# A change to a kernel

A Trainium2 kernel in raw Bass. Each change is traced through the code before it is run; then its result is given, and at the end why.

## The inputs

The reference program's inputs, by name, type and shape:

~~~text
x: float32 [8, 128, 256]
ctx_2048: float32 [8, 128, 256]
mask_Bx1x2048_fk1: float32 [8, 1, 256]
mask_BxS2_bk0: bool [8, 128]
L0_xattn_Wq: float32 [128, 128]
L0_xattn_bq: float32 [128]
L0_xattn_Wk: float32 [128, 128]
L0_xattn_bk: float32 [128]
L0_xattn_Wv: float32 [128, 128]
L0_xattn_bv: float32 [128]
L0_ffn_gate_w: float32 [256, 8]
L0_ffn_gate_b: float32 [8]
L0_ffn_w1: float32 [8, 256, 1024]
L0_ffn_b1: float32 [8, 1024]
L0_ffn_w2: float32 [8, 1024, 256]
L0_ffn_b2: float32 [8, 256]
L1_xattn_context_lens: int32 [1]
L1_xattn_Wq: float32 [256, 256]
L1_xattn_bq: float32 [256]
L1_xattn_gq: float32 [256]
L1_xattn_Wk: float32 [256, 256]
L1_xattn_bk: float32 [256]
L1_xattn_gk: float32 [256]
L1_xattn_Wv: float32 [256, 256]
L1_xattn_bv: float32 [256]
L1_xattn_Wk_img: float32 [256, 256]
L1_xattn_bk_img: float32 [256]
L1_xattn_gk_img: float32 [256]
L1_xattn_Wv_img: float32 [256, 256]
L1_xattn_bv_img: float32 [256]
L1_xattn_Wo: float32 [256, 256]
L1_xattn_bo: float32 [256]
L1_ffn_W1: float32 [1024, 256]
L1_ffn_b1: float32 [1024]
L1_ffn_W2: float32 [256, 1024]
L1_ffn_b2: float32 [256]
L1_ffn_s_act1: float32 [1]
L1_ffn_s_act2: float32 [1]
L2_xattn_Wq: float32 [256, 2048]
L2_xattn_Wk: float32 [256, 2048]
L2_xattn_Wv: float32 [256, 2048]
L2_xattn_Wo: float32 [2048, 256]
L2_ffn_W: float32 [256, 256]
L2_ffn_b: float32 [256]
L2_ffn_lora_A: float32 [8, 16, 256]
L2_ffn_lora_B: float32 [8, 256, 16]
L2_ffn_gate_w: float32 [8, 256]
L2_ffn_gate_b: float32 [8]
L3_ffn_attn_norm_w: float32 [256]
L3_ffn_q_w: float32 [2048, 256]
L3_ffn_k_w: float32 [512, 256]
L3_ffn_v_w: float32 [512, 256]
L3_ffn_o_w: float32 [256, 2048]
L3_ffn_q_norm_w: float32 [128]
L3_ffn_k_norm_w: float32 [128]
L3_ffn_ffn_norm_w: float32 [256]
L3_ffn_gate_w: float32 [8, 256]
L3_ffn_wg: float32 [8, 176, 256]
L3_ffn_wu: float32 [8, 176, 256]
L3_ffn_wd: float32 [8, 256, 176]
~~~

## The kernel

This version passes the check below. Parts that the changes do not touch are left out, as marked.

~~~python
from contextlib import ExitStack
import numpy as np
import concourse.bass as bass
from concourse import mybir
# ... lines 5 to 10 stand in the diff
B, T, D = 8, 128, 256
NT = B * T
KD = D // 128
NE = 8
H = 16
NEG = 1.0e6
F0 = 1024
FC = F0 // 128
# ... lines 19 to 23 left out
LN_FIRST = B
class Arena:
    def __init__(self, base):
        self.base, self.at = base, 0
    def view(self, shape, dtype=F32):
# ... lines 29 to 33 left out
        if dtype != F32:
            flat = flat.bitcast(dtype)
        if len(shape) == 2:
            return flat
        names = "abcdef"[:len(shape) - 1]
        return flat.rearrange(f"p ({' '.join(names)}) -> p {' '.join(names)}",
                              **dict(zip(names, shape[1:])))
# ... lines 41 to 47 stand in the diff
    ex = ExitStack()
    with ex:
        def sb(name, shape, dt=F32):
            return ex.enter_context(nc.sbuf_tensor(name, shape, dt))
        def sem(name):
            return ex.enter_context(nc.semaphore(name))
        P = ex.enter_context(nc.psum_tensor("P", [128, 8, 512], F32))
        X = sb("X", [128, B, D])
        XN = sb("XN", [128, B, D])
        XNT = sb("XNT", [128, KD, NT + T])
        CX = sb("CX", [128, B, D])
        CT = sb("CT", [128, KD, NT + T])
        idf = sb("idf", [128, 128])
        idb = sb("idb", [128, 128], BF16)
        ones = sb("ones", [128, 128])
# ... lines 63 to 67 left out
        big1 = sb("big1", [128, 16384])
        big2 = sb("big2", [128, 10240])
        big3 = sb("big3", [128, 10800])
        small = sb("small", [128, 4400])
        sm = Arena(small)
        ld_x, ld_c, ld_id = sem("ld_x"), sem("ld_c"), sem("ld_id")
        cst_p, cst_v = sem("cst_p"), sem("cst_v")
        ln_st, ln_mv, ln_ve, ln_rs, xn_ready = map(
            sem, ("ln_st", "ln_mv", "ln_ve", "ln_rs", "xn_ready"))
        tb_pe, tb_ev = sem("tb_pe"), sem("tb_ev")
        g_step, g_exp = sem("g_step"), sem("g_exp")
        def wait_alone(eng, signal, value):
            if not isinstance(value, int):
                eng.compute_val(value)
                eng.wait_ge(ld_id, 16)
            eng.wait_ge(signal, value)
        def ln_stats(dve, call, u, b, final=None):
            if final:
                wait_alone(dve, *final)
            dve.bn_stats(lstat[:, u, :], X[:, b, :]).then_inc(ln_st, 1)
            wait_alone(dve, ln_st, call + 1)
            dve.bn_aggr(lmv[:, u, :], lstat[:, u, :]).then_inc(ln_mv, 1)
            dve.wait_ge(ln_mv, call + 1)
            dve.tensor_scalar(lve[:, u, :], lmv[:, u, 1:2], EPS_LN, None, ALU.add).then_inc(ln_ve, 1)
        def ln_apply(dve, call, u, b):
            dve.wait_ge(ln_rs, call + 1)
            dve.tensor_scalar(XN[:, b, :], X[:, b, :], lmv[:, u, 0:1], lrs[:, u, :],
                              ALU.subtract, ALU.mult).then_inc(xn_ready, 1)
        def ln_rsqrt(pool, call, u):
            pool.wait_ge(ln_ve, call + 1)
            pool.tensor_tensor(lrs[:, u, :], lve[:, u, :], mhalf[:, 0:1], ALU.pow).then_inc(ln_rs, 1)
        def transposes_pe(pe, s, src):
            for b in range(B):
                pe.wait_ge(xn_ready, B * s + b + 1)
# ... lines 102 to 150 left out
        a_stk = [[sem(f"a_stk{p}{half}") for half in range(2)] for p in range(2)]
        a_ld0, a_ldv, a_qb, a_ve, a_ab, a_free = map(sem, ("a_ld0", "a_ldv", "a_qb", "a_ve", "a_ab", "a_free"))
        def s0_loads(sp):
# ... lines 154 to 156 left out
            sp.dma_start(msk8, mask).then_inc(a_msk, 16)
            sp.dma_start(X[:, 0:2, :], x_cbt[:, 0:2, :]).then_inc(a_ld0, 16)
            for dst, src in ((wqT, a_wqT), (wkT, a_wkT), (bqk[:, 0:1], a_bq), (bqk[:, 1:2], a_bk),
                             (CX[:, 0:2, :], ctx_cbt[:, 0:2, :]), (TMf[:, 0:2 * D], rows(mask_row[:, 0:2 * D]))):
                sp.dma_start(dst, src).then_inc(a_ld, 16)
            sp.dma_start(idf[:, :], ident).then_inc(ld_id, 16)
            sp.wait_ge(a_one, 1)
            sp.dma_start(SCR1, onerow).then_inc(a_exd, 16)
            sp.wait_ge(a_exs, 12)
            sp.dma_start(SCRE[:, 0], exq).then_inc(a_exd, 16)
            sp.dma_start(SCRE[:, 1], exk).then_inc(a_exd, 16)
            sp.dma_start(X[:, 2:8, :], x_cbt[:, 2:8, :]).then_inc(ld_x, 16)
            sp.dma_start(CX[:, 2:8, :], ctx_cbt[:, 2:8, :]).then_inc(ld_c, 16)
            for dst, src in ((wvT, a_wvT), (bvb, rows(a_bv)), (tmT, maskT), (selm, a_sel),
                             (TMf[:, 2 * D:], rows(mask_row[:, 2 * D:]))):
                sp.dma_start(dst, src).then_inc(a_ldv, 16)
            sp.dma_start(CT[:, :, 0:NT], ctxT.rearrange("(k p) n -> p k n", p=128)).then_inc(ld_c, 16)
            sp.wait_ge(a_exd, 48)
        def s0_stack(sp, n, half):
# ... lines 176 to 180 left out
            for i in range(3):
                q = SCR[n, i, 0].rearrange("(d h) t -> d (h t)", h=H)[:, cols]
                k = SCR[n, :, 1].rearrange("j (d h) t -> d j (h t)", h=H)[:, :, cols]
                sp.dma_start(QS[p][24 * i:24 * i + 24, h0:h0 + 8, :].rearrange("p h t -> p (h t)"),
                             q.rearrange("d (a n) -> d a n", a=1).broadcast_to([8, 3, 8 * D])).then_inc(done, 16)
                sp.dma_start(KS[p][24 * i:24 * i + 24, h0:h0 + 8, :].rearrange("p h t -> p (h t)"), k).then_inc(done, 16)
            for e, S in enumerate((QS, KS)):
                sp.dma_start(S[p][72:90, h0:h0 + 8, :], SCRE[n, e].rearrange("r (a t) -> r a t", a=1)
                             .broadcast_to([18, 8, D])).then_inc(done, 16)
        def s0_sp(sp):
            def split_out(n):
                sp.wait_ge(a_parts, n + 1)
                sp.dma_start(SCR[n].rearrange("i a c t -> c (i a) t"),
                             parts.rearrange("p i a t -> p (i a) t")).then_inc(a_scr, 16)
                sp.wait_ge(a_scr, 16 * (n + 1))
            def max_rows(n):
                sp.wait_ge(a_mtc, n + 1)
                for i in range(3):
                    sp.dma_start(QS[n % 2][90 + i:91 + i, :, :].rearrange("p h t -> p (h t)"),
                                 mTs[32 * i:32 * i + 32, :]).then_inc(a_mrow, 16)
# ... lines 201 to 203 left out
            for p in range(2):
                sp.dma_start(KS[p][90:93, :, :].rearrange("p h t -> p (h t)"), SCR1).then_inc(a_exd, 16)
            sp.wait_ge(a_exd, 80)
# ... lines 207 to 211 left out
            max_rows(0)
            for n in range(1, B):
                if n + 1 < B:
                    s0_stack(sp, n + 1, 0)
                if n + 2 < B:
                    split_out(n + 2)
# ... lines 218 to 225 stand in the diff
                if n == 0:
                    pe.wait_ge(a_ld, 96)
                else:
                    pe.wait_ge(a_qb, n)
                if n == 2:
                    pe.wait_ge(ld_c, 32)
# ... lines 232 to 242 left out
            def scores(n, h):
                if h % 8 == 0:
                    pe.wait_ge(a_stk[n % 2][h // 8], 128 * (n // 2) + 128)
# ... lines 246 to 251 left out
            def turned(n, h):
                if h == 0:
                    pe.wait_ge(a_mrow, 48 * n + 48)
                if n == 0 and h == 0:
                    pe.wait_ge(a_exd, 80)
                if n > 0 or h > 1:
                    pe.wait_ge(a_e, H * n + h - 1)
                for c in range(2):
                    t = pe.matmul(P[:, 2 + h % 2, c * D:c * D + D], KS[n % 2][0:93, h, c * 128:c * 128 + 128],
                                  QS[n % 2][0:93, h, :], start=True, stop=True)
                t.then_inc(a_p2, 1)
            def weigh(n, q):
                if q == 0:
                    pe.wait_ge(a_vp, n + 1)
# ... lines 266 to 276 left out
            def place(n):
                pe.wait_ge(a_ab, n + 1)
                if n > 0:
                    pe.wait_ge(a_o, n)
# ... lines 281 to 284 left out
                t.then_inc(a_ot, 1)
# ... lines 286 to 363 left out
        def s0_dve(dve):
            def finish(m, h):
                call = LN_FIRST + m
# ... lines 367 to 443 left out
        def s0_pool(pool):
            def split(n):
                pool.wait_ge(a_qb, n + 1)
                if n == 0:
                    pool.wait_ge(a_ld, 96)
                else:
                    pool.wait_ge(a_scr, 16 * n)
                if n == 2:
                    pool.wait_ge(a_ldv, 80)
                pool.tensor_tensor(qkf, qkb, TM[:, n:n + 1, :].broadcast_to([128, 2, D]), ALU.mult).then_inc(a_qkf, 1)
                pool.wait_ge(a_qkf, n + 1)
                pool.tensor_copy(parts[:, 0], qkf).then_inc(a_p, 1)
                pool.wait_ge(a_p, 3 * n + 1)
                pool.tensor_tensor(qkr, qkf, parts[:, 0], ALU.subtract).then_inc(a_p, 1)
                pool.wait_ge(a_p, 3 * n + 2)
                pool.tensor_copy(parts[:, 1], qkr).then_inc(a_p, 1)
                pool.wait_ge(a_p, 3 * n + 3)
                pool.tensor_tensor(parts[:, 2], qkr, parts[:, 1], ALU.subtract).then_inc(a_parts, 1)
            def scale(m):
                pool.wait_ge(a_rz, m + 1)
                pool.tensor_tensor(Rz, Rz, TM[:, m, :], ALU.mult).then_inc(a_rt, 1)
            def values(n):
# ... lines 466 to 468 left out
                if n == 0:
                    pool.wait_ge(a_zero, 2)
                    pool.wait_ge(a_ldv, 80)
                pool.tensor_tensor(Vt, Vt, bvb.rearrange("p (a d) -> p a d", a=1).broadcast_to([128, 2, 128]),
                                   ALU.add).then_inc(a_cc, 1)
                pool.wait_ge(a_cc, n + 1)
# ... lines 475 to 480 left out
                t.then_inc(a_vp, 1)
# ... lines 482 to 486 left out
            split(1)
            for n in range(B + 2):
                if n >= 2:
                    scale(n - 2)
                    ln_rsqrt(pool, LN_FIRST + n - 2, 0)
                if n < B:
# ... lines 493 to 502 stand in the diff
        LG = sm.view([128, B, NE])
        comb = sm.view([128, B, NE])
        ccomb = sm.view([128, 2, B])
        ge = sm.view([128, B, NE])
        gt = [sm.view([128, B * NE, NE]) for _ in range(2)]
        low = sm.view([128, NE * NE])
# ... lines 509 to 518 stand in the diff
                ins.then_inc(g_step, 1)
                dve.wait_ge(g_step, k[0])
            def over_e(v):
                return v.rearrange("p (b a) -> p b a", a=1).broadcast_to([128, B, NE])
            step(dve.tensor_reduce(gm[:, 0], LG, AX.X, ALU.max))
            step(dve.tensor_tensor(ge, LG, over_e(gm[:, 0]), ALU.subtract))
# ... lines 525 to 528 left out
            for b in range(B):
                o = other[:, b:b + 1, :].broadcast_to([128, NE, NE])
                for g, op in ((0, ALU.is_gt), (1, ALU.is_equal)):
                    t = dve.tensor_tensor(gt[g][:, b * NE:b * NE + NE, :], o, mine[:, b * NE:b * NE + NE, :], op)
            step(t)
            step(dve.tensor_tensor(gt[1].rearrange("p (b e) f -> p b (e f)", b=B),
                                   gt[1].rearrange("p (b e) f -> p b (e f)", b=B),
# ... lines 536 to 544 stand in the diff
            step(dve.tensor_tensor(gm[:, 1], gm[:, 1], gm[:, 2], ALU.add))
            step(dve.reciprocal(gm[:, 3], gm[:, 1]))
            step(dve.tensor_tensor(comb, comb, over_e(gm[:, 3]), ALU.mult))
        def gates_act(act, c):
            act.wait_ge(g_step, 14 * c + 2)
            act.activation(ge, ge, ACT.Exp).then_inc(g_exp, 1)
        def logits_pe(pe, c, weights, loaded, pe_done, act_done, turned):
            pe.wait_ge(loaded[0], loaded[1])
            for t in range(2):
                pe.wait_ge(tb_ev, B * (c - 1) + 4 * t + 4)
                for k in range(KD):
                    m = pe.matmul(P[0:NE, 2 + t, :], weights[:, k, :], XNT[:, k, 512 * t:512 * t + 512],
                                  start=(k == 0), stop=(k == KD - 1))
                m.then_inc(pe_done, 1)
            for b in range(B):
                pe.wait_ge(act_done, b // 4 + 1)
                m = pe.transpose(P[:, 4, b * NE:b * NE + NE], lgT[:, b * T:b * T + T], idf[0:NE, 0:NE])
            m.then_inc(turned, 1)
        def logits_act(act, pe_done, act_done):
            for t in range(2):
                act.wait_ge(pe_done, t + 1)
                act.activation(lgT[:, 512 * t:512 * t + 512], P[0:NE, 2 + t, :], ACT.Copy).then_inc(act_done, 1)
        def s1_sp0(sp):
# ... lines 568 to 687 stand in the diff
        def pairs(eng, steps):
            with eng.Fori(0, B // 2) as i:
                for step in steps:
                    for u in range(2):
                        step(u, 2 * i + u)
        def mine(n, k=1, j=None):
            return k * (n + 2) + (k if j is None else j)
        def before(n, k=1, j=None):
# ... lines 696 to 721 left out
        c_m = [sm.view([128, H]) for _ in range(2)]
        c_rzt = [sm.view([128, H]) for _ in range(2)]
        c_sst, c_vet, c_rst = (sm.view([128, 2, 2]) for _ in range(3))
        (c_ld, c_cur, c_pj, c_qkf, c_v, c_ss, c_ve, c_rs, c_qkn, c_tr, c_qkT, c_kbd, c_s, c_mx, c_sub, c_exp,
         c_t, c_PT, c_pv, c_rz, c_o, c_ot, c_oT, c_y, c_yb, c_x) = (
            sem("c_" + n) for n in ("ld cur pj qkf v ss ve rs qkn tr qkT kbd s mx sub exp t PT pv rz o ot oT y yb x"
# ... lines 728 to 733 stand in the diff
                sp.dma_start(dst, src).then_inc(c_ld, 16)
            for dst, src in ((d_w1f, d_w1.rearrange("(k p) f -> p k f", p=128)),
                             (d_w2f, d_w2.rearrange("(f p) d -> p f d", p=128))):
                sp.dma_start(dst, src).then_inc(d_ld, 16)
        def heads8(u, c):
            return P[:, 4 * u + 2:4 * u + 4, :].rearrange("p a (h t) -> p (a h) t", t=T)
        def s2_pe(pe):
# ... lines 741 to 744 left out
            def project(u, n):
                pe.wait_ge(c_cur, mine(n))
# ... lines 747 to 754 left out
            def turn(u, n):
                pe.wait_ge(c_qkn, mine(n))
                for j in range(4):
                    m = pe.transpose(P[:, 4 * u, j * T:j * T + T],
                                     c_qn[u][:, j // 2, j % 2 * 128:j % 2 * 128 + 128], idf[:, :])
                m.then_inc(c_tr, 1)
            def scores(c):
                def step(u, n):
                    pe.wait_ge(c_kbd, mine(n, 2, c + 1))
                    if c == 0:
                        pe.wait_ge(c_PT, before2(n, u))
                    else:
                        pe.wait_ge(c_sub, mine2(n, u, 1))
                    for a in range(2):
                        m = pe.matmul(P[:, 4 * u + 2 + a, :], c_qT[u][:, c, :],
                                      c_kb[u][:, c, 4 * a:4 * a + 4, :], start=True, stop=True)
                    m.then_inc(c_s, 1)
                return step
            def turn_probs(c):
                def step(u, n):
                    pe.wait_ge(c_exp, mine2(n, u, c + 1))
                    if c == 0:
                        pe.wait_ge(c_sub, mine2(n, u, 2))
                    else:
                        pe.wait_ge(c_PT, mine2(n, u, 1))
                    for h in range(8):
                        m = pe.transpose(heads8(u, c)[:, h, :], c_sc[u][:, 8 * c + h, :], idf[:, :])
                    m.then_inc(c_t, 1)
# ... lines 783 to 803 left out
        def s2_dve(dve):
# ... lines 805 to 810 left out
            def bias(u, n):
# ... lines 812 to 835 left out
                def step(u, n):
                    dve.wait_ge(c_s, mine2(n, u, c + 1))
                    mx = c_m[u][:, 8 * c:8 * c + 8]
                    dve.tensor_reduce(mx, heads8(u, c), AX.X, ALU.max).then_inc(c_mx, 1)
                    dve.wait_ge(c_mx, mine2(n, u, c + 1))
                    dve.wait_ge(c_t, before2(n, u))
                    dve.tensor_tensor(c_sc[u][:, 8 * c:8 * c + 8, :], heads8(u, c),
                                      mx.rearrange("p (h a) -> p h a", a=1).broadcast_to([128, 8, T]),
                                      ALU.subtract).then_inc(c_sub, 1)
# ... lines 845 to 883 left out
                def step(u, n):
                    act.wait_ge(c_sub, mine2(n, u, c + 1))
                    h = c_sc[u][:, 8 * c:8 * c + 8, :]
                    act.activation(h, h, ACT.Exp, scale=0.25).then_inc(c_exp, 1)
                return step
            def copy_probs(c):
                def step(u, n):
                    act.wait_ge(c_t, mine2(n, u, c + 1))
                    act.wait_ge(c_pv, before(n))
                    act.activation(c_pt[u][:, 8 * c:8 * c + 8, :], heads8(u, c), ACT.Copy).then_inc(c_PT, 1)
# ... lines 894 to 899 left out
            def step(u, n):
                wait_alone(pool, sem_used, before(n))
                pool.tensor_copy(xt[u], XNT[:, :, bass.ds(n * T, T)])
                pool.tensor_copy(ct[u], CT[:, :, bass.ds(n * T, T)]).then_inc(sem_cur, 1)
# ... lines 904 to 937 left out
        def s3_dve(dve):
            k = [0]
            def step(ins):
                k[0] += 1
                ins.then_inc(d_st, 1)
                dve.wait_ge(d_st, k[0])
# ... lines 944 to 967 left out
            def bias(b, inv, scale, a, r, m, s):
# ... lines 969 to 1205 left out
        def s5_pe(pe):
# ... lines 1207 to 1217 left out
            def turn(u, n):
                pe.wait_ge(f_c, mine(n))
                pe.wait_ge(f_T, before(n))
                pe.transpose(P[:, u, 0:128], f_xc[u], idf[:, :]).then_inc(f_t, 1)
# ... lines 1222 to 1289 left out
        def s6_pe(pe):
# ... lines 1291 to 1300 left out
            def turn(u, n):
                pe.wait_ge(m_pn, mine(n))
                pe.wait_ge(m_T, before(n))
                pe.transpose(P[:, 2 + u, 0:T], m_t[u], idf[:, :]).then_inc(m_tr, 1)
# ... lines 1305 to 1322 left out
        def s6_dve(dve):
# ... lines 1324 to 1331 left out
            def mask_mul(u, n):
                dve.wait_ge(m_sc, mine(n))
                dve.wait_ge(m_exp, before(n))
                dve.scalar_tensor_tensor(out=m_s[u], in0=P[:, 4 + u, 0:T], scalar=1.0 / 16.0,
                                         in1=m_mul[:, bass.ds(n * T, T)], op0=ALU.mult, op1=ALU.mult).then_inc(m_a, 1)
            def mask_add(u, n):
                dve.wait_ge(m_a, mine(n))
                dve.tensor_tensor(m_s[u], m_s[u], m_add[:, bass.ds(n * T, T)], ALU.add).then_inc(m_b, 1)
            def maximum(u, n):
                dve.wait_ge(m_b, mine(n))
                dve.tensor_reduce(m_mx[u], m_s[u], AX.X, ALU.max, negate=True).then_inc(m_max, 1)
# ... lines 1343 to 1345 left out
            def valid(u, n):
                dve.wait_ge(m_rz, mine(n))
                dve.tensor_tensor(m_r[u], m_r[u], m_val[:, bass.ds(n, 1)], ALU.mult).then_inc(m_rv, 1)
# ... lines 1349 to 1351 left out
            def add(u, n):
                dve.wait_ge(m_y, mine(n))
                dve.tensor_tensor(slot_of(X, n), slot_of(X, n), P[:, 6 + u, 0:D], ALU.add).then_inc(m_x, 1)
# ... lines 1355 to 1358 left out
        def s6_pool(pool):
            pool.sem_inc(m_cur, 2)
            pool.wait_ge(tb_ev, 6 * B)
            def get(u, n):
                wait_alone(pool, m_sc, before(n))
                pool.tensor_copy(m_xt[u], XNT[:, :, bass.ds(n * T, T)]).then_inc(m_cur, 1)
# ... lines 1365 to 1384 left out
        h_pq, h_pkv, h_qt, h_kt, h_s, h_t, h_pv, h_y, i_lg, i_lt, i_up, i_dn = pe_again = (
            a_qk, a_p1, a_p2, a_pv, a_v, a_mt, a_ot, c_pj, c_tr, c_s, c_t, c_pv)
        (h_tab, h_h2, h_r1, h_qrd, h_k1, h_k2, h_krd, h_vs, h_max, h_bias, h_rz, h_pn, h_oT, h_hid, h_x,
         i_LG, i_a, i_acc) = dve_again = (
            a_zero, a_one, a_max, a_m, a_x, a_mp, a_mtc, a_exs, a_free, a_rz, a_o, a_tmq, c_qkf, c_v, c_qkn,
            c_kbd, c_mx, c_sub)
# ... lines 1391 to 1397 stand in the diff
                eng.sem_clear(s)
        def s7_sp(sp):
            for dst, src in ((h_an, rows(h_norm)), (h_fn, rows(i_norm)), (h_qw, rows(h_qn)), (h_kw, rows(h_kn)),
                             (h_c, h_cos), (h_sn, h_sin), (h_ca, causal)):
                sp.dma_start(dst, src).then_inc(h_lt, 16)
            sp.wait_ge(xn_ready, 6 * B)
            for dst, src in ((h_wks, h_wk), (h_wvs, h_wv), (h_wqs, h_wq)):
                sp.dma_start(dst, src.rearrange("(k p) n -> p k n", p=128)).then_inc(h_ld, 16)
            sp.dma_start(h_wos, h_wo.rearrange("(h p) d -> p h d", p=128)).then_inc(h_ld, 16)
        def s7_pe(pe):
            for signal in (h_pq, h_pkv, h_qt, h_kt, h_s, h_t, h_pv, h_y):
                pe.sem_inc(signal, 1)
# ... lines 1410 to 1428 left out
            def turn(bank, src, done):
                for j in range(4):
                    t = pe.transpose(P[:, bank, j * T:j * T + T], src[:, j, :], idf[:, :])
                t.then_inc(done, 1)
# ... lines 1433 to 1550 left out
        def s7_dve(dve):
# ... lines 1552 to 1565 left out
            def rotate(bank, C, S, done):
                src = P[:, bank, :].rearrange("p (j d) -> p j d", j=4)
# ... lines 1568 to 1690 left out
        def s8_pe(pe):
            transposes_pe(pe, 8, XN)
            logits_pe(pe, 8, i_gs, (i_ld, 16), i_lg, i_lgT, i_lt)
            def up(r, q, u):
                for c in range(2):
                    if not (isinstance(r, int) and r == 0):
                        pe.wait_ge(i_a, 2 * r + c - 1)
                    for bank, w in ((c, i_wgs), (2 + c, i_wus)):
                        for k in range(KD):
                            m = pe.matmul(P[:, bank, :], w[u][:, k, 128 * c:128 * c + 128],
                                          XNT[:, k, 512 * (q % 2):512 * (q % 2) + 512], start=(k == 0),
                                          stop=(k == KD - 1))
                    m.then_inc(i_up, 1)
            def down(r, q):
                for t in range(4):
                    pe.wait_ge(i_acc, B + 4 * r + t - 1)
                    for c in range(2):
                        if t == 0:
                            pe.wait_ge(i_a, 2 * r + c + 1)
                        m = pe.matmul(P[:, 6 + t % 2, 0:D], i_as[q % 2][c][:, t * T:t * T + T], i_wds[q // 2][:, c, :],
                                      start=(c == 0), stop=(c == 1))
                    m.then_inc(i_dn, 1)
# ... lines 1713 to 1715 left out
            def body(i, last):
                for q in range(4):
                    r = 4 * i + q
                    if not (last and q == 3):
                        if q == 1:
                            pe.wait_ge(i_w[1], 64 * i + 64)
                        if q == 3:
                            pe.wait_ge(i_w[0], 64 * i + 128)
                        up(r + 1, (q + 1) % 4, (q + 1) % 4 // 2)
                    down(r, q)
            experts(pe, body)
        def s8_act(act):
# ... lines 1728 to 1730 left out
            def body(i, last):
                for q in range(4):
                    r = 4 * i + q
                    for c in range(2):
                        act.wait_ge(i_up, 2 * r + c + 1)
                        act.activation(i_si[c], P[:, c, :], ACT.Silu).then_inc(i_sl, 1)
            experts(act, body)
        def s8_dve(dve):
# ... lines 1739 to 1748 left out
            def body(i, last):
# ... lines 1750 to 1769 left out
        def s8_pool(pool):
            pool.wait_ge(g_step, 42)
            def body(i, last):
                for u in range(2):
                    wait_alone(pool, i_acc, 16 * i + 8 * u + 1)
                    pool.tensor_copy(ccomb[:, u, :], comb[:, :, bass.ds(2 * i + u, 1)].rearrange("p b a -> p (b a)")
                                     if not isinstance(i, int) else comb[:, :, 2 * i + u]).then_inc(i_cc, 1)
# ... lines 1777 to 1779 left out
        def _(sp):
# ... lines 1781 to 1791 left out
            for half in range(2):
                sp.wait_ge(i_acc, B + 60 + 4 * half)
                sp.dma_start(out[4 * half:4 * half + 4].rearrange("b c t -> c b t"),
                             X[:, 4 * half:4 * half + 4, :]).then_inc(ld_x, 16)
            sp.wait_ge(ld_x, 48)
        @block.gpsimd
        def _(pool):
            pool.memset(mhalf[:, :], -0.5).then_inc(cst_p, 1)
            pool.memset(ones[:, :], 1.0).then_inc(cst_p, 1)
# ... lines 1801 to 1825 left out
        def _(dve):
            dve.wait_ge(a_ld0, 16)
            ln_stats(dve, 0, 0, 0)
            ln_stats(dve, 1, 1, 1)
            ln_apply(dve, 0, 0, 0)
            ln_apply(dve, 1, 1, 1)
            s0_masks(dve)
            dve.wait_ge(ld_x, 16)
            for b in range(2, B):
                ln_stats(dve, b, b % 2, b)
# ... lines 1836 to 1841 stand in the diff
            dve.tensor_copy(idb[:, :], idf[:, :]).then_inc(cst_v, 1)
            s0_dve(dve)
            s1_dve(dve)
            s2_dve(dve)
            s3_dve(dve)
            s4_dve(dve)
# ... lines 1848 to 1864 left out
def _layout(i):
# ... lines 1866 to 1868 left out
    row = lambda v: c(v.reshape(1, -1))
    f = {k: np.asarray(v) for k, v in i.items()}
    m = f["mask_Bx1x2048_fk1"]
    sel = np.zeros((128, 4, 128), np.float32)
# ... lines 1873 to 1879 left out
    ang = np.outer(t, freq.astype(np.float32)).astype(np.float32)
    cos, sin = np.cos(ang), np.sin(ang)
    wT = lambda w: c(w.T)
    out = {
        "x": f["x"], "ctx": f["ctx_2048"], "ctxT": c(f["ctx_2048"].reshape(NT, D).T),
        "mask": c(m.reshape(B, D)), "maskT": c(m.reshape(B, 2, 128).transpose(2, 0, 1)),
# ... lines 1886 to 1893 stand in the diff
        "c_bv": row(f["L1_xattn_bv_img"]), "c_wo": f["L1_xattn_Wo"], "c_bo": row(f["L1_xattn_bo"]),
        "head16": np.repeat(np.eye(8, dtype=np.float32), 16, 0),
        "d_w1": wT(f["L1_ffn_W1"]), "d_b1": col(f["L1_ffn_b1"]), "d_w2": wT(f["L1_ffn_W2"]), "d_b2": row(f["L1_ffn_b2"]),
        "d_s1": row(f["L1_ffn_s_act1"]), "d_s2": row(f["L1_ffn_s_act2"]),
        "e_wq": f["L2_xattn_Wq"], "e_wk": f["L2_xattn_Wk"], "e_wv": f["L2_xattn_Wv"], "e_wo": f["L2_xattn_Wo"],
        "f_w": c(np.concatenate([f["L2_ffn_W"].T, f["L2_ffn_lora_A"].reshape(128, D).T, f["L2_ffn_gate_w"].T], 1)),
# ... lines 1900 to 1924 left out
~~~

## The check

Each version is built for the chip and then run in the instruction-level simulator with its race detector on. The run must end, and the outputs must be finite and agree with the reference within bounds. A version can fail by a data race, a semaphore race, a deadlock, NaN or inf, wrong values, a read of memory that it has not written, or a refusal by the build. The simulator fills memory that was never written with NaN and refuses most reads of bytes that still belong to an earlier tile.

## Change 1, to the kernel above

~~~diff
--- before.py
+++ after.py
@@ -5,6 +5,8 @@
 F32 = mybir.dt.float32
 BF16 = mybir.dt.bfloat16
 U8 = mybir.dt.uint8
+U32 = mybir.dt.uint32
+I32 = mybir.dt.int32
 ALU = mybir.AluOpType
 ACT = mybir.ActivationFunctionType
 AX = mybir.AxisListType
@@ -41,7 +43,7 @@
 def rows(ap, n=128):
     return ap.broadcast_to([n, ap.shape[-1]])
 def build(nc, x, ctx, ctxT, mask, maskT, kvmask, a_wqT, a_wkT, a_wvT, a_bq, a_bk, a_bv, a_sel,
-          b_gate, b_gateb, b_w1, b_b1, b_w2, b_b2, c_w, c_bqk, c_gqk, c_bv, c_wo, c_bo, head16,
+          b_gate, b_gateb, b_w1, b_w2, b_b2, b_upper, b_steps, c_w, c_bqk, c_gqk, c_bv, c_wo, c_bo, head16,
           d_w1, d_b1, d_w2, d_b2, d_s1, d_s2, e_wq, e_wk, e_wv, e_wo,
           f_w, f_bias, f_lb, h_norm, h_wq, h_wk, h_wv, h_wo, h_qn, h_kn, h_cos, h_sin,
           i_norm, i_gate, i_wg, i_wu, i_wd, ident, lower, causal, out):
@@ -218,8 +220,8 @@
                 max_rows(n)
                 if n + 1 < B:
                     s0_stack(sp, n + 1, 1)
-                if n in (2, 4):
-                    s1_weights(sp, n // 2 - 1, n // 2 - 1)
+                if n == 4:
+                    s1_clear(sp)
         def s0_pe(pe):
             def project(n):
                 pe.wait_ge(xn_ready, n + 1)
@@ -493,10 +495,16 @@
                     values(n)
                 if n + 2 < B:
                     split(n + 2)
-        w1s = [big1[:, 2048 * u:2048 * u + 2048].rearrange("p (k f) -> p k f", k=KD) for u in range(2)]
-        w2s = [big1[:, 4096 + 2048 * u:6144 + 2048 * u].rearrange("p (f d) -> p f d", f=FC) for u in range(2)]
-        hT = [big1[:, 8192 + 4096 * u:12288 + 4096 * u].rearrange("p (f t) -> p f t", f=FC) for u in range(2)]
-        b1s = [sm.view([128, FC]) for _ in range(2)]
+        zero = big1[:, 0:D]
+        NB = 2 * NT // 128 + NE - 1
+        w1x = [big1[:, 2056 * u:2056 * u + 2056] for u in range(3)]
+        w2x = [big1[:, 6168 + 2048 * u:8216 + 2048 * u].rearrange("p (f d) -> p f d", f=FC) for u in range(3)]
+        hT = [big1[:, 12312 + 1024 * u:13336 + 1024 * u].rearrange("p (f t) -> p f t", f=FC) for u in range(2)]
+        GA, GB = (big1[:, 2048 * u:2048 * u + 2048].rearrange("p (b d) -> p b d", b=B) for u in range(2))
+        b2a = Arena(big2)
+        xg = [b2a.view([128, D]) for _ in range(4)]
+        xgT = [b2a.view([128, KD, 128]) for _ in range(2)]
+        ysb = [b2a.view([128, D]) for _ in range(NB)]
         gw = sm.view([128, KD, NE])
         gbb = sm.view([128, NE])
         lgT = big3[0:NE, 0:NT]
@@ -509,10 +517,28 @@
         gm = sm.view([128, 4, B])
         combT = big3[0:NE, NT:2 * NT]
         b2w = big3[0:NE, 2 * NT:2 * NT + D]
-        (b_ld, b_lg, b_lgT, b_lt, b_LG, b_cT, b_cTs, b_up, b_h, b_dn, b_acc, b_cc) = (
-            sem("b_" + n) for n in "ld lg lgT lt LG cT cTs up h dn acc cc".split())
-        b_w = [sem("b_w0"), sem("b_w1")]
-        def gates(dve, c, on_exp, with_all):
+        upper = b2a.view([128, 128])
+        steps = b2a.view([128, NE + NB])
+        sel, posm, hit = (b2a.view([128, B, NE]) for _ in range(3))
+        nb8, lowb = (b2a.view([128, NE, NE]) for _ in range(2))
+        nb, base = b2a.view([128, NE]), b2a.view([128, NE])
+        pA, pS, pB, wA, wB = (b2a.view([128, B]) for _ in range(5))
+        iA, iB = (b2a.view([128, B]).bitcast(U32) for _ in range(2))
+        ends = b2a.view([1, NB, NE])
+        ebf = b2a.view([1, NB])
+        eb = b2a.view([1, NB]).bitcast(I32)
+        XG = nc.dram_tensor("moe_x", (NB * 128, D), F32, kind="Internal").ap()
+        YG = nc.dram_tensor("moe_y", (NB * 128, D), F32, kind="Internal").ap()
+        (b_ld, b_lg, b_lgT, b_lt, b_LG, b_cT, b_cTs, b_up, b_h, b_dn, b_acc) = (
+            sem("b_" + n) for n in "ld lg lgT lt LG cT cTs up h dn acc".split())
+        b_w = [sem("b_w0"), sem("b_w1"), sem("b_w2")]
+        b_rank, b_tr, b_pos, b_y, b_xt = a_mt, a_ot, a_m, a_o, a_x
+        RANK0, TR0, POS0, Y0, XT0 = B, B, 3 * B, B, B
+        b_sc = a_scr
+        b_xg, XG0 = [a_stk[0][0], a_stk[0][1], a_stk[1][0], a_stk[1][1]], 128 * (B // 2)
+        b_ys, YS0 = a_mrow, 48 * B
+        b_ga = (a_ld, a_msk, a_exd, a_ld0)
+        def gates(dve, c, on_exp, with_all, chosen=None):
             k = [14 * c]
             def step(ins):
                 k[0] += 1
@@ -536,9 +562,10 @@
                                    low.rearrange("p (a n) -> p a n", a=1).broadcast_to([128, B, NE * NE]), ALU.mult))
             step(dve.tensor_tensor(gt[0], gt[0], gt[1], ALU.add))
             cf = comb.rearrange("p b e -> p (b e)")
+            best = comb if chosen is None else chosen
             step(dve.tensor_reduce(cf, gt[0], AX.X, ALU.add))
-            step(dve.tensor_scalar(cf, cf, 1.5, None, ALU.is_lt))
-            step(dve.tensor_tensor(comb, comb, ge, ALU.mult))
+            step(dve.tensor_scalar(best.rearrange("p b e -> p (b e)"), cf, 1.5, None, ALU.is_lt))
+            step(dve.tensor_tensor(comb, best, ge, ALU.mult))
             step(dve.tensor_reduce(gm[:, 1], comb, AX.X, ALU.add))
             step(dve.tensor_reduce(gm[:, 2], ge, AX.X, ALU.add))
             step(dve.tensor_scalar(gm[:, 2], gm[:, 2], 1e-9 if with_all else 0.0, None, ALU.mult))
@@ -568,120 +595,208 @@
             for dst, src in ((gw, b_gate.rearrange("(k p) e -> p k e", p=128)), (gbb, rows(b_gateb)),
                              (low, rows(lower))):
                 sp.dma_start(dst, src).then_inc(b_ld, 16)
-        def s1_weights(sp, u, e):
-            sp.dma_start(w1s[u], b_w1[e].rearrange("(k p) f -> p k f", p=128)).then_inc(b_w[u], 16)
-            sp.dma_start(w2s[u], b_w2[e].rearrange("(f p) d -> p f d", p=128)).then_inc(b_w[u], 16)
-            sp.dma_start(b1s[u], b_b1[e]).then_inc(b_w[u], 16)
+        def s1_clear(sp):
+            sp.wait_ge(a_zero, 3)
+            sp.dma_start(XG.rearrange("(j p) d -> p j d", p=128),
+                         zero.rearrange("p (a d) -> p a d", a=1).broadcast_to([128, NB, D])).then_inc(a_exd, 16)
         def s1_sp(sp):
-            sp.wait_ge(xn_ready, 2 * B)
-            sp.dma_start(b2w, b_b2).then_inc(b_ld, 16)
-            with sp.Fori(0, 3) as i:
-                for u in range(2):
-                    wait_alone(sp, b_dn, B + 16 * i + 8 * u + 8)
-                    s1_weights(sp, u, 2 * i + 2 + u)
+            def weights1(j, e):
+                sp.dma_start(w1x[j % 3], b_w1[bass.ds(e, 1)].rearrange("a p n -> p (a n)")).then_inc(b_w[j % 3], 16)
+            def weights2(j, e):
+                sp.dma_start(w2x[j % 3], b_w2[bass.ds(e, 1)].rearrange("a p (f d) -> p (a f) d", f=FC)).then_inc(
+                    b_w[j % 3], 16)
+            def block_in(j):
+                if j >= 4:
+                    sp.wait_ge(b_tr, TR0 + j - 3)
+                sp.dma_start(xg[j % 4], XG[128 * j:128 * j + 128, :]).then_inc(b_xg[j % 4], 16)
+            sp.wait_ge(b_pos, POS0 + 8)
+            e = [sp.value_load(eb[0:1, j:j + 1], min_val=0, max_val=NE - 1) for j in range(NB)]
+            for j in range(3):
+                weights1(j, e[j])
+                weights2(j, e[j])
+            sp.wait_ge(b_pos, POS0 + 9)
+            sp.wait_ge(b_sc, 16 * 16)
+            for j in range(4):
+                block_in(j)
+            for j in range(NB):
+                if j + 3 < NB:
+                    sp.wait_ge(b_up, FC * (j + 1))
+                    weights1(j + 3, e[j + 3])
+                if j + 4 < NB:
+                    block_in(j + 4)
+                if j + 3 < NB:
+                    sp.wait_ge(b_dn, B + j + 1)
+                    weights2(j + 3, e[j + 3])
+                sp.wait_ge(b_y, Y0 + j + 1)
+                sp.dma_start(YG[128 * j:128 * j + 128, :], ysb[j]).then_inc(b_ys, 16)
         def experts(eng, body):
             with eng.Fori(0, 3) as i:
                 body(i, False)
             body(3, True)
         def s1_pe(pe):
             transposes_pe(pe, 1, XN)
-            logits_pe(pe, 1, gw, (b_ld, 64), b_lg, b_lgT, b_lt)
+            logits_pe(pe, 1, gw, (b_ld, 96), b_lg, b_lgT, b_lt)
+            pe.wait_ge(g_step, 7)
+            seen = sel.rearrange("p b e -> p (b e)")
+            pe.matmul(P[:, 7, 0:B * NE], upper, seen, start=True, stop=False)
+            for b in range(B - 1):
+                m = pe.matmul(P[:, 7, NE * b + NE:B * NE].rearrange("p (b e) -> p b e", e=NE), ones[:, :],
+                              sel[:, b:b + 1, :].broadcast_to([128, B - 1 - b, NE]), start=False, stop=(b == B - 2))
+            for b in range(B):
+                m = pe.matmul(P[:, 6, 0:NE], ones[:, :], sel[:, b, :], start=(b == 0), stop=(b == B - 1))
+            m.then_inc(b_rank, 1)
             pe.wait_ge(g_step, 14)
             for b in range(B):
-                m = pe.transpose(P[0:NE, 5 + b // 4, b % 4 * T:b % 4 * T + T], comb[:, b, :], idf[:, :])
+                m = pe.transpose(P[0:NE, 5 - b // 4, b % 4 * T:b % 4 * T + T], comb[:, b, :], idf[:, :])
             m.then_inc(b_cT, 1)
             pe.wait_ge(b_cTs, 1)
             for b in range(B):
                 if b >= 2:
                     pe.wait_ge(b_acc, b - 1)
                 pe.matmul(P[:, 2 + b % 2, 0:D], combT[:, b * T:b * T + T], b2w, start=True, stop=True).then_inc(b_dn, 1)
-            def up(r, q, e_u):
+            def turn(j):
+                pe.wait_ge(b_xg[j % 4], XG0 + 16 * (j // 4) + 16)
+                if j >= 2:
+                    pe.wait_ge(b_xt, XT0 + j - 1)
+                for k in range(KD):
+                    m = pe.transpose(P[:, 4 + j % 2, k * 128:k * 128 + 128], xg[j % 4][:, k * 128:k * 128 + 128], idf[:, :])
+                m.then_inc(b_tr, 1)
+            def up(j):
+                pe.wait_ge(b_w[j % 3], 32 * (j // 3) + 32)
+                pe.wait_ge(b_xt, XT0 + j + 1)
+                if j == 0:
+                    pe.wait_ge(b_cTs, 1)
+                if j >= 2:
+                    pe.wait_ge(b_h, FC * (j - 1))
                 for f in range(FC):
-                    if not (isinstance(r, int) and r == 0 and f < 2):
-                        pe.wait_ge(b_h, 8 * r + f - 1)
                     for k in range(KD):
-                        m = pe.matmul(P[:, f % 2, :], w1s[e_u][:, k, f * 128:f * 128 + 128],
-                                      XNT[:, k, 512 * (q % 2):512 * (q % 2) + 512], start=(k == 0), stop=(k == KD - 1))
+                        m = pe.matmul(P[:, 2 * (j % 2) + f // 4, f % 4 * 128:f % 4 * 128 + 128],
+                                      w1x[j % 3][:, k * F0 + f * 128:k * F0 + f * 128 + 128], xgT[j % 2][:, k, :],
+                                      start=(k == 0), stop=(k == KD - 1))
                     m.then_inc(b_up, 1)
-            def down(r, q):
-                for t in range(4):
-                    pe.wait_ge(b_acc, B + 4 * r + t - 1)
-                    for f in range(FC):
-                        if t == 0:
-                            pe.wait_ge(b_h, 8 * r + f + 1)
-                        m = pe.matmul(P[:, 6 + t % 2, 0:D], hT[q % 2][:, f, t * T:t * T + T], w2s[q // 2][:, f, :],
-                                      start=(f == 0), stop=(f == FC - 1))
-                    m.then_inc(b_dn, 1)
-            pe.wait_ge(b_w[0], 48)
-            up(0, 0, 0)
-            def body(i, last):
-                for q in range(4):
-                    r = 4 * i + q
-                    if not (last and q == 3):
-                        if q == 1:
-                            pe.wait_ge(b_w[1], 48 * i + 48)
-                        if q == 3:
-                            pe.wait_ge(b_w[0], 48 * i + 96)
-                        up(r + 1, (q + 1) % 4, (q + 1) % 4 // 2)
-                    down(r, q)
-            experts(pe, body)
+            def down(j):
+                if j == 0:
+                    pe.wait_ge(b_pos, POS0 + 4)
+                if j >= 2:
+                    pe.wait_ge(b_y, Y0 + j - 1)
+                for f in range(FC):
+                    pe.wait_ge(b_h, FC * j + f + 1)
+                    m = pe.matmul(P[:, 6 + j % 2, 0:D], hT[j % 2][:, f, :], w2x[j % 3][:, f, :],
+                                  start=(f == 0), stop=(f == FC - 1))
+                m.then_inc(b_dn, 1)
+            pe.wait_ge(b_acc, B)
+            turn(0)
+            turn(1)
+            up(0)
+            for j in range(NB):
+                if j + 2 < NB:
+                    turn(j + 2)
+                if j + 1 < NB:
+                    up(j + 1)
+                down(j)
         def s1_act(act):
             transposes_act(act, 1)
             logits_act(act, b_lg, b_lgT)
             gates_act(act, 0)
             act.wait_ge(b_cT, 1)
-            act.activation(combT.rearrange("e (a t) -> e a t", a=2), P[0:NE, 5:7, :], ACT.Copy).then_inc(b_cTs, 1)
-            def body(i, last):
-                for q in range(4):
-                    r = 4 * i + q
-                    for f in range(FC):
-                        act.wait_ge(b_up, 8 * r + f + 1)
-                        if f == 0:
-                            act.wait_ge(b_dn, B + 4 * r - 4)
-                        act.activation(hT[q % 2][:, f, :], P[:, f % 2, :], ACT.Gelu_apprx_tanh,
-                                       bias=b1s[q // 2][:, f:f + 1]).then_inc(b_h, 1)
-            experts(act, body)
+            for half in range(2):
+                t = act.activation(combT[:, 512 * half:512 * half + 512], P[0:NE, 5 - half, :], ACT.Copy)
+            t.then_inc(b_cTs, 1)
+            for j in range(NB):
+                for f in range(FC):
+                    act.wait_ge(b_up, FC * j + f + 1)
+                    if f == 0 and j >= 2:
+                        act.wait_ge(b_dn, B + j - 1)
+                    act.activation(hT[j % 2][:, f, :], P[:, 2 * (j % 2) + f // 4, f % 4 * 128:f % 4 * 128 + 128],
+                                   ACT.Gelu_apprx_tanh, bias=w1x[j % 3][:, 2 * F0 + f:2 * F0 + f + 1]).then_inc(b_h, 1)
         def s1_dve(dve):
             dve.wait_ge(b_lt, 1)
-            dve.wait_ge(b_ld, 64)
+            dve.wait_ge(b_ld, 96)
             dve.tensor_tensor(LG, P[:, 4, 0:B * NE].rearrange("p (b e) -> p b e", b=B),
                               gbb.rearrange("p (a e) -> p a e", a=1).broadcast_to([128, B, NE]), ALU.add).then_inc(b_LG, 1)
             dve.wait_ge(b_LG, 1)
-            gates(dve, 0, True, False)
+            gates(dve, 0, True, False, sel)
+            k = [POS0]
+            def step(ins):
+                k[0] += 1
+                ins.then_inc(b_pos, 1)
+                dve.wait_ge(b_pos, k[0])
+            def over_b(v):
+                return v.rearrange("p (b a) -> p b a", a=1).broadcast_to([128, B, NE])
+            def over_e(v):
+                return v.rearrange("p (a e) -> p a e", a=1).broadcast_to([v.shape[0], B, NE])
+            dve.wait_ge(b_rank, RANK0 + 1)
+            dve.wait_ge(b_ld, 96)
+            step(dve.tensor_tensor(nb8, P[:, 6, 0:NE].rearrange("p (e a) -> p e a", a=1).broadcast_to([128, NE, NE]),
+                                   over_e(steps[:, 0:NE]), ALU.is_gt))
+            step(dve.tensor_reduce(nb, nb8, AX.X, ALU.add))
+            step(dve.tensor_tensor(lowb, low.rearrange("p (e f) -> p e f", e=NE), over_e(nb), ALU.mult))
+            step(dve.tensor_reduce(base, lowb, AX.X, ALU.add))
+            dve.tensor_tensor(nb, nb, base, ALU.add)
+            step(dve.scalar_tensor_tensor(out=posm, in0=over_e(base), scalar=128.0,
+                                          in1=P[:, 7, 0:B * NE].rearrange("p (b e) -> p b e", b=B),
+                                          op0=ALU.mult, op1=ALU.add))
+            dve.tensor_tensor(ends, nb[0:1].rearrange("p (a e) -> p a e", a=1).broadcast_to([1, NB, NE]),
+                              steps[0:1, NE:NE + NB].rearrange("p (j a) -> p j a", a=1).broadcast_to([1, NB, NE]),
+                              ALU.is_le)
+            step(dve.tensor_tensor(posm, posm, sel, ALU.mult))
+            dve.tensor_reduce(ebf, ends, AX.X, ALU.add)
+            dve.tensor_reduce(pS, posm, AX.X, ALU.add)
+            step(dve.tensor_reduce(pA, posm, AX.X, ALU.max))
+            dve.tensor_copy(iA, pA)
+            dve.tensor_tensor(pB, pS, pA, ALU.subtract)
+            step(dve.tensor_scalar(eb, ebf, float(NE - 1), None, ALU.min))
+            step(dve.tensor_copy(iB, pB))
+            for p, w in ((pA, wA), (pB, wB)):
+                step(dve.tensor_tensor(hit, posm, over_b(p), ALU.is_equal))
+                step(dve.tensor_tensor(hit, hit, comb, ALU.mult))
+                step(dve.tensor_reduce(w, hit, AX.X, ALU.add))
             for b in range(B):
                 dve.wait_ge(b_dn, b + 1)
                 dve.tensor_tensor(X[:, b, :], X[:, b, :], P[:, 2 + b % 2, 0:D], ALU.add).then_inc(b_acc, 1)
-            def body(i, last):
-                for q in range(4):
-                    r = 4 * i + q
-                    for t in range(4):
-                        tile = 4 * (q % 2) + t
-                        dve.wait_ge(b_dn, B + 4 * r + t + 1)
-                        if t == 0:
-                            dve.wait_ge(b_cc, 2 * i + q // 2 + 1)
-                            dve.wait_ge(b_acc, B + 4 * r)
-                        dve.scalar_tensor_tensor(out=X[:, tile, :], in0=P[:, 6 + t % 2, 0:D],
-                                                 scalar=ccomb[:, q // 2, tile:tile + 1], in1=X[:, tile, :],
-                                                 op0=ALU.mult, op1=ALU.add).then_inc(b_acc, 1)
-            experts(dve, body)
-            dve.wait_ge(b_acc, B + 64)
-            close_stage(dve, 1)
-        def s1_pool(pool):
-            pool.wait_ge(g_step, 14)
-            def body(i, last):
-                for u in range(2):
-                    wait_alone(pool, b_acc, 16 * i + 8 * u + 1)
-                    pool.tensor_copy(ccomb[:, u, :], comb[:, :, bass.ds(2 * i + u, 1)].rearrange("p b a -> p (b a)")
-                                     if not isinstance(i, int) else comb[:, :, 2 * i + u]).then_inc(b_cc, 1)
-            experts(pool, body)
-            close_stage_pool(pool, 1)
-        def close_stage(dve, s):
+            def turned(j):
+                dve.wait_ge(b_tr, TR0 + j + 1)
+                if j >= 2:
+                    dve.wait_ge(b_up, FC * (j - 1))
+                dve.tensor_copy(xgT[j % 2].rearrange("p k t -> p (k t)"), P[:, 4 + j % 2, 0:D]).then_inc(b_xt, 1)
+            turned(0)
+            turned(1)
+            for j in range(NB):
+                if j + 2 < NB:
+                    turned(j + 2)
+                dve.wait_ge(b_dn, B + j + 1)
+                dve.tensor_copy(ysb[j], P[:, 6 + j % 2, 0:D]).then_inc(b_y, 1)
             for b in range(B):
-                call = LN_FIRST + B * s + b
-                ln_stats(dve, call, b % 2, b)
+                dve.wait_ge(b_ga[b // 2], 64)
+                dve.scalar_tensor_tensor(out=X[:, b, :], in0=GA[:, b, :], scalar=wA[:, b:b + 1], in1=X[:, b, :],
+                                         op0=ALU.mult, op1=ALU.add).then_inc(b_acc, 1)
+                dve.wait_ge(b_acc, B + 2 * b + 1)
+                dve.scalar_tensor_tensor(out=X[:, b, :], in0=GB[:, b, :], scalar=wB[:, b:b + 1], in1=X[:, b, :],
+                                         op0=ALU.mult, op1=ALU.add).then_inc(b_acc, 1)
+                call = LN_FIRST + B + b
+                ln_stats(dve, call, b % 2, b, (b_acc, B + 2 * b + 2))
                 if b > 0:
                     ln_apply(dve, call - 1, (b - 1) % 2, b - 1)
-            ln_apply(dve, LN_FIRST + B * s + B - 1, (B - 1) % 2, B - 1)
+            ln_apply(dve, LN_FIRST + 2 * B - 1, (B - 1) % 2, B - 1)
+        def s1_pool(pool):
+            pool.wait_ge(b_pos, POS0 + 9)
+            pool.wait_ge(a_exd, 96)
+            for signal in (b_sc, *b_ga):
+                pool.sem_clear(signal)
+            for b in range(B):
+                for i in (iA, iB):
+                    pool.indirect_dma_start(XG, bass.IndirectOffsetOnAxis(ap=i[:, b:b + 1], axis=0),
+                                            XN[:, b, :], None).then_inc(b_sc, 16)
+            pool.wait_ge(b_ys, YS0 + 16 * NB)
+            for b in range(B):
+                signal = b_ga[b // 2]
+                for i, G in ((iA, GA), (iB, GB)):
+                    pool.indirect_dma_start(G[:, b, :], None, YG,
+                                            bass.IndirectOffsetOnAxis(ap=i[:, b:b + 1], axis=0)).then_inc(signal, 16)
+                if b >= 3:
+                    ln_rsqrt(pool, LN_FIRST + B + b - 3, (b - 3) % 2)
+            for b in range(B - 3, B):
+                ln_rsqrt(pool, LN_FIRST + B + b, b % 2)
         def close_stage_pool(pool, s):
             for b in range(B):
                 ln_rsqrt(pool, LN_FIRST + B * s + b, b % 2)
@@ -728,6 +843,8 @@
                                     "").split())
         def s2_sp(sp):
             sp.wait_ge(xn_ready, 2 * B)
+            for dst, src in ((b2w, b_b2), (upper, b_upper), (steps, rows(b_steps))):
+                sp.dma_start(dst, src).then_inc(b_ld, 16)
             for dst, src in ((cw, c_w.rearrange("(k p) n -> p k n", p=128)),
                              (cwo, c_wo.rearrange("(k p) n -> p k n", p=128)), (cbqk, rows(c_bqk)),
                              (cgqk, rows(c_gqk)), (cbv, rows(c_bv)), (cbo, rows(c_bo)), (hm, head16)):
@@ -1391,7 +1508,7 @@
         h_qss, h_kss, h_qT, h_kT, h_exp, h_PT, h_yss, i_lgT, i_sl = act_again = (
             a_e, c_ss, c_qkT, c_exp, c_PT, c_oT, b_lgT, b_cTs, b_h)
         h_cA, h_cB, h_qve, h_rqs, h_kve, h_rks, h_yve, h_yrs, i_cc = pool_again = (
-            a_qkf, a_vp, a_p, a_parts, a_cc, c_cur, c_ve, c_rs, b_cc)
+            a_qkf, a_vp, a_p, a_parts, a_cc, c_cur, c_ve, c_rs, a_rt)
         h_ld, h_lt, h_s0, h_v0, h_r0, i_ld, i_z = map(sem, ("h_ld", "h_lt", "h_s0", "h_v0", "h_r0", "i_ld", "i_z"))
         def again(eng, sems):
             for s in sems:
@@ -1836,6 +1953,7 @@
                 if b > 2:
                     ln_apply(dve, b - 1, (b - 1) % 2, b - 1)
             ln_apply(dve, B - 1, (B - 1) % 2, B - 1)
+            dve.memset(big1[:, 0:D], 0.0).then_inc(a_zero, 1)
             dve.memset(XNT[:, :, NT:], 0.0)
             dve.memset(CT[:, :, NT:], 0.0)
             dve.wait_ge(ld_id, 16)
@@ -1886,8 +2004,13 @@
         "kvmask": c(f["mask_BxS2_bk0"]).reshape(1, NT),
         "a_wqT": c(f["L0_xattn_Wq"][dh].T), "a_wkT": c(f["L0_xattn_Wk"][dh].T), "a_wvT": wT(f["L0_xattn_Wv"]),
         "a_sel": sel, "a_bq": col(f["L0_xattn_bq"][dh]), "a_bk": col(f["L0_xattn_bk"][dh]), "a_bv": row(f["L0_xattn_bv"]),
-        "b_gate": f["L0_ffn_gate_w"], "b_gateb": row(f["L0_ffn_gate_b"]), "b_w1": f["L0_ffn_w1"],
-        "b_b1": c(f["L0_ffn_b1"].reshape(NE, FC, 128).transpose(0, 2, 1)), "b_w2": f["L0_ffn_w2"], "b_b2": f["L0_ffn_b2"],
+        "b_gate": f["L0_ffn_gate_w"], "b_gateb": row(f["L0_ffn_gate_b"]),
+        "b_w1": c(np.concatenate([
+            f["L0_ffn_w1"].reshape(NE, KD, 128, F0).transpose(0, 2, 1, 3).reshape(NE, 128, KD * F0),
+            f["L0_ffn_b1"].reshape(NE, FC, 128).transpose(0, 2, 1)], 2)),
+        "b_w2": c(f["L0_ffn_w2"].reshape(NE, FC, 128, D).transpose(0, 2, 1, 3).reshape(NE, 128, FC * D)),
+        "b_b2": f["L0_ffn_b2"], "b_upper": np.triu(np.ones((128, 128), np.float32), 1),
+        "b_steps": row(np.concatenate([128.0 * np.arange(NE), np.arange(2 * NT // 128 + NE - 1)]).astype(np.float32)),
         "c_w": c(np.concatenate([f["L1_xattn_Wq"], f["L1_xattn_Wk_img"], f["L1_xattn_Wv_img"]], 1)),
         "c_bqk": row(np.concatenate([f["L1_xattn_bq"], f["L1_xattn_bk_img"]])),
         "c_gqk": row(np.concatenate([f["L1_xattn_gq"], f["L1_xattn_gk_img"]])),
~~~

### Trace

1. Hunks, in order.
 - U32/I32 dtypes; `build` drops `b_b1`, adds `b_upper`, `b_steps`.
 - `s0_sp`: weight loads at n=2,4 become `s1_clear(sp)` at n=4.
 - Stage 1 buffers: `zero`, `w1x`, `w2x`, `hT`, `GA/GB` in big1; `xg`, `xgT`, `ysb` and routing tables in big2; DRAM `XG`, `YG`; semaphores a_mt, a_ot, a_m, a_o, a_x, a_scr, a_stk, a_mrow, a_ld, a_msk, a_exd, a_ld0 take second uses.
 - `gates`: optional `sel` output.
 - `s1_*`: dense experts become 23 gathered blocks over PSUM banks 0-7.
 - `s2_sp`: loads b2w, upper, steps under b_ld. `i_cc` becomes a_rt.
 - DVE main: memset of big1[:, 0:256], a_zero +1. `_layout`: repacked weights.

2. Space. big2: xg 4*256 = 1024, xgT 2*256 = 512, ysb 23*256 = 5888, then 128+31+192+128+16+40+16+184+46 = 781; 8205 of 10240 floats. big1: hT ends at 12312+2048 = 14360 of 16384. Both fit. Where the stage 2 weights lie is in left-out lines.

3. b_ld: three increments in `s1_sp0` (48) and three in `s2_sp` (48) give 96, the value waited. The call order of `s1_sp` and `s2_sp` is left out. If `s1_sp` came first it would wait on b_pos, which needs b_ld 96. The printed lines do not decide it, but the old `xn_ready` wait in each is consistent with either order.

4. Routing arithmetic. In `gates`, counting back from the final multiply at 14: reciprocal 13, add 12, scale 11, reduces 10 and 9, `comb` product 8, `best` 7. PE's `g_step, 7` therefore sees `sel`. Bank 7 gets `upper` (p < m) over 64 columns, then `ones` adds earlier tiles' columns, with only the first matmul clearing bits. nb counts thresholds 0..896 below the count, so it is ceil(count/128), at most 8. Blocks total at most 16+7 = 23 = NB. `base` is the exclusive prefix through `low`. A position of 0 matches unselected entries in `hit`, but the product with `comb` removes them. The values hold.

5. DVE steps without waits: does `ends` read stale `nb`? `tensor_tensor(nb, nb, base, ALU.add)` is followed by the `posm` step, whose wait to POS0+5 stands before `ends`; the Trainium skill's VectorE page measures one intervening op as removing the stale read. `ebf`, `pS`, `pB` each have a stepped op between writer and reader. b_pos 8 is `eb`, 9 is `iB`, as SP and Pool expect.

6. Cleared semaphores. Pool clears after b_pos+9 and a_exd 96. Could DVE's wait for 64 on a_ld be met by the old 96? DVE reaches it only after b_dn for block 22, which needs xg loads, which need b_sc 256, which follows the clears. Closed. SP waiting for 256 on a_scr sees an old value of at most 128, so only the 16 scatters can meet it.

7. a_exd: 16+32+32 = 80, then the clear of XG makes 96. The earlier 80 wait precedes n=4, so no mix of increments. Pool waits for 96 before scattering into XG. XG itself is ordered.

8. The source of that clear. `zero = big1[:, 0:D]` is read by the DMA signalling a_exd. `w1x[0]` is big1[:, 0:2056], overlapping columns 0..255. SP writes it by `weights1(0, e[0])` after only `sp.wait_ge(b_pos, POS0 + 8)`. Does that imply a_exd 96? The DVE chain to b_pos needs b_rank, b_ld and g_step, none fed by this DMA in the printed lines. The only printed wait for 96 is Pool's, and SP's wait on Pool (b_sc) comes after the three weight loads. Thus no wait on a_exd orders the read of `zero` with the write to w1x[0]. The DMA page lets descriptors on one engine's queue finish reading in order, which may protect hardware, but the kernel holds no wait on a_exd for it.

9. `up(j)` for j=0: f=0 writes bank 0 columns 0..127 and increments b_up to 1. f=1 immediately writes bank 0 columns 128..255; there is no wait within the f loop. ACT waits `b_up, FC * j + f + 1` = 1, then reads `P[:, 0, 0:128]`. Is anything holding PE off bank 0 during that read? The removed code used bank `f % 2` with `pe.wait_ge(b_h, 8 * r + f - 1)` before each f; the new code waits on b_h only once per j, for j >= 2. So PE writes f=1,2,3 into bank 0 while ACT reads f=0 from it, on all four quadrants.

10. The PSUM page states that a TensorE write and a ScalarE read in the same bank and quadrant collide even at disjoint columns. Timing makes overlap practically sure: PE goes on to f=1 with no wait, while one activation with a pointer bias takes about 280 ns plus 0.833 ns per element. Middle block j=10: banks 0 and 1, wait b_h 72 frees block 8's banks, then the same overlap for f=0..3 and f=4..7. Last block 22 repeats it in banks 0 and 1.

11. Other block hand-offs. turn(j) uses bank 4+j%2 and waits b_xt for block j-2; DVE reads after both transposes. down(j) uses 6+j%2 and waits b_y; one increment at the end. weights1 reload waits b_up for all f of j, but the bias column sits in that same w1x slot and is read by ACT's gelu.

12. That last point followed: `sp.wait_ge(b_up, FC * (j + 1))` then `weights1(j + 3, ...)` overwrites w1x[j%3] including columns 2048..2055. ACT reads `w1x[j % 3][:, 2 * F0 + f]` after b_up, possibly later than the final b_up. For j=0, b_up 8 lets SP issue the load while ACT still has several gelus of block 0 whose bias is in the slot. No b_h wait stands on SP. This is another unordered pair.

13. `value_load` of 23 registers kept live on SP, and Pool's indirect DMAs with [128,1] offsets, are legal as far as the printed lines say; the register limit is not stated by the Trainium skill.

14. Weighing. Three unordered accesses stand: zero against w1x[0], PE writes against ACT reads in one bank, and the bias columns against the weight reload. The earliest in the run is the `zero` pair; the bank conflict and the bias overwrite recur in every early block. All are data races. A build refusal over registers, or a hidden call-order problem, is the smaller alternative. The forecast is a reported data race.

Verdict before the run: it fails with a data race (chance of passing: 9 in 100).

### Result

The version failed with a data race.

~~~text
PsumBankConflict: PSUM bank conflict (core 0): Activation READ(P) and the earlier PE WRITE(P) both use PSUM bank 0, partitions 0-31, and nothing orders them: the earlier instruction is PE instruction #912 and engine Activation is only synchronized with PE instructions through #906.
Prior Instruction I-6686 :  PE Matmult out=[dt.float32@P_set+384:[[4096, 128], [1, 128]]] in=[dt.float32@big2_set+1152:[[10240, 128], [1, 128]], dt.float32@big1_set+1408:[[16384, 128], [1, 128]]] start_tensor_calc=False stop_tensor_calc=True tile_size=(128, 128) tile_position=(0, 0)  update:S[b_up]++1
Current Instruction I-2115 : ACT Activation wait:S[b_up]>=1 out=[dt.float32@big1_set+12312:[[16384, 128], [1, 128]]] in=[dt.float32@P_set:[[4096, 128], [1, 128]], dt.float32@big1_set+2048:[[16384, 128], [1, 1]], 1, 0] func=ActivationFunctionType.Gelu_apprx_tanh  update:S[b_h]++1
~~~

## Trying a fix

Step 9 found this. The ACT read at `P` offset 0 is block 0, f=0; the PE write at `P_set+384` with weights at `big1_set+1408` is f=3, k=1, six matmuls after #906. ACT must wait for its bank's four groups. Steps 8 and 12 are mended too.

~~~diff
--- before.py
+++ after.py
@@ -621,5 +621,5 @@
             for j in range(NB):
                 if j + 3 < NB:
-                    sp.wait_ge(b_up, FC * (j + 1))
+                    sp.wait_ge(b_h, FC * (j + 1))
                     weights1(j + 3, e[j + 3])
                 if j + 4 < NB:
@@ -705,5 +705,5 @@
             for j in range(NB):
                 for f in range(FC):
-                    act.wait_ge(b_up, FC * j + f + 1)
+                    act.wait_ge(b_up, FC * j + f // 4 * 4 + 4)
                     if f == 0 and j >= 2:
                         act.wait_ge(b_dn, B + j - 1)
@@ -727,4 +727,5 @@
                 return v.rearrange("p (a e) -> p a e", a=1).broadcast_to([v.shape[0], B, NE])
             dve.wait_ge(b_rank, RANK0 + 1)
+            dve.wait_ge(a_exd, 96)
             dve.wait_ge(b_ld, 96)
             step(dve.tensor_tensor(nb8, P[:, 6, 0:NE].rearrange("p (e a) -> p e a", a=1).broadcast_to([128, NE, NE]),
~~~

ACT reads a bank only after its last matmul, and `up(j)` already waits for block j-2's gelus before refilling it. SP's `b_h` wait covers the bias and, through ACT, the matmuls. DVE's `a_exd` wait comes before `b_pos` 9, hence before Pool's clear, and holds `w1x[0]` behind the read of `zero`. No cycle of waits appears. Hidden races in stage 1's tail or in left-out stage 2 views of `big2` remain the main risk. Chance of passing: 72 in 100.

The patched version passed the check.

The run confirms the three hunks together; the patched version was not run on a chip. Waiting for 4 or 8 groups of each block cures the bank fault and gives up ACT's start on a half-filled bank. The `b_h` wait orders step 12's bias reads and holds the reload back until the block's gelus end. The need of the `a_exd` wait for the check is unproven. ACT's wait is one cure and not the only one, against the "must" of the try: PE could instead wait on `b_h` before it writes the next group into the bank.

## Why change 1 failed

The deciding rule is the PSUM page's: a TensorE write and a ScalarE read in one bank and quadrant collide even at disjoint columns. Before the change, groups alternated over banks `f % 2`, and PE waited `b_h, 8 * r + f - 1` before refilling one. A result on the chip would be at risk too: the page reports PSUM_COLLISION and mostly wrong data for the colliding reader.

The trace in hindsight. The forecast of a data race was right. Steps 9 and 10 decided it.

Step 14 ranks the `zero` pair as the earliest in the run, but the reported pair is the bank 0 one. Block 0's matmuls, which need the load of `w1x[0]`, had already run by then, and no conflict over `zero` was reported. The runs therefore do not bear out steps 8 and 14 where they count that pair as a data race. Both DMAs are issued from SP, and within one ring a later packet's write comes after an earlier packet's read, which may order this pair; nothing is ordered across engines, and the runs do not show which packets share a ring. The patched version's `a_exd` wait orders the pair in any case.

Step 12's pair is unordered in the code as printed, though no run reported it; the patched version's `b_h` wait orders it. Steps 2 and 3 rested partly on left-out lines.

To carry over. When several matmul groups of a loop are packed into one PSUM bank, check every write to that bank, in the quadrants that are read, against each read by another engine. Either the reader waits for the last write, or PE waits for the reader before its next one. The increment of the reader's own group does not order the groups after it.
